# A change to a kernel

A Trainium2 kernel in Tile for eight cores. Each change is traced through the code before it is run; then its result is given, and at the end why.

## The reference

~~~python
import numpy as np
import jax
import jax.numpy as jnp
def _softmax(x, axis=-1):
    return jax.nn.softmax(x, axis=axis)
def _gelu(x):
    return jax.nn.gelu(x, approximate=True)
def _silu(x):
    return jax.nn.silu(x)
def _sigmoid(x):
    return jax.nn.sigmoid(x)
def _layernorm(x, axis=-1, eps=1e-05):
    m = jnp.mean(x, axis=axis, keepdims=True)
    v = jnp.var(x, axis=axis, keepdims=True)
    return (x - m) / jnp.sqrt(v + eps)
def _scatter_add(tgt, idx, src, axis=0):
    return tgt.at[idx].add(src)
def _segment_sum(src, seg, n):
    return jax.ops.segment_sum(src, seg, n)
kernel_name = 'mk_flamingo_gated_d1_seqx_r4_1dc17b'
def setup_float32(seed: int=0):
    np.random.seed(seed)
    _w = jnp.asarray
    def _rec_inputs():
        import jax
        import jax.numpy as jnp
        _rk = jax.random.key(0)
        x = -0.0002928 + 1 * jax.random.normal(jax.random.fold_in(_rk, 1), (4, 1024, 256), jnp.float32)
        _lenS = 1024 - jax.random.randint(jax.random.fold_in(_rk, 7), (4,), 0, max(1, 1024 // 4) + 1, jnp.int32)
        _lenS2 = 77 - jax.random.randint(jax.random.fold_in(_rk, 8), (4,), 0, max(1, 77 // 4) + 1, jnp.int32)
        _ctx_1024P = jax.random.normal(jax.random.fold_in(_rk, 11), (4, 16, 256), jnp.float32)
        _ctx_1024c = jax.random.dirichlet(jax.random.fold_in(_rk, 511), 0.3 * jnp.ones((16,), jnp.float32), (4, 77))
        _ctx_1024t = jnp.einsum('bsk,bkd->bsd', _ctx_1024c, _ctx_1024P)
        _ctx_1024t = _ctx_1024t * jax.lax.rsqrt(jnp.mean(jnp.square(_ctx_1024t)) + 1e-12) * 0.953939
        ctx_1024 = -1.39393e-06 + 0.999914 * (_ctx_1024t + 0.3 * jax.random.normal(jax.random.fold_in(_rk, 611), (4, 77, 256), jnp.float32))
        _g = jax.random.normal(jax.random.fold_in(_rk, 9001), (2, 1), jnp.float32)
        _g = jnp.sign(_g) * jnp.maximum(jnp.abs(_g), 1.0) + (_g == 0) * 1.0
        g_xattn = _g[0]
        g_ffn = _g[1]
        return (x, ctx_1024, g_xattn, g_ffn)
    x, ctx_1024, g_xattn, g_ffn = _rec_inputs()
    def _L0_xattn_setup():
        import jax, jax.numpy as jnp
        import numpy as np
        import math
        HEADS = 16
        D_MODEL = 256
        D_K = D_MODEL // HEADS
        key = jax.random.key(0)
        ks = jax.random.split(key, 11)
        B, S = (2, 512)
        s = 1.0 / math.sqrt(D_MODEL)
        return {'q': jax.random.normal(ks[0], (B, S, D_MODEL), jnp.float32), 'k': jax.random.normal(ks[1], (B, S, D_MODEL), jnp.float32), 'v': jax.random.normal(ks[2], (B, S, D_MODEL), jnp.float32), 'Wq': jax.random.normal(ks[3], (D_MODEL, D_MODEL), jnp.float32) * s, 'bq': jax.random.normal(ks[4], (D_MODEL,), jnp.float32) * s, 'Wk': jax.random.normal(ks[5], (D_MODEL, D_MODEL), jnp.float32) * s, 'bk': jax.random.normal(ks[6], (D_MODEL,), jnp.float32) * s, 'Wv': jax.random.normal(ks[7], (D_MODEL, D_MODEL), jnp.float32) * s, 'bv': jax.random.normal(ks[8], (D_MODEL,), jnp.float32) * s, 'Wo': jax.random.normal(ks[9], (D_MODEL, D_MODEL), jnp.float32) * s, 'bo': jax.random.normal(ks[10], (D_MODEL,), jnp.float32) * s}
    _L0_xattn_all = _L0_xattn_setup()
    _L0_xattn_in = {k: v for k, v in _L0_xattn_all.items() if k in ('Wq', 'bq', 'Wk', 'bk', 'Wv', 'bv', 'Wo', 'bo')}
    del _L0_xattn_all
    def _L0_ffn_setup():
        import jax, jax.numpy as jnp
        import numpy as np
        EMBED_DIM = 256
        HIDDEN_DIM = 1024
        NUM_EXPERTS = 8
        TOP_K = 2
        key = jax.random.key(0)
        ks = jax.random.split(key, 4)
        std1 = float(np.sqrt(2.0 / EMBED_DIM))
        std2 = float(np.sqrt(2.0 / HIDDEN_DIM))
        x = jax.random.normal(ks[0], (1, 512, EMBED_DIM), dtype=jnp.float32)
        w_router = jax.random.normal(ks[1], (EMBED_DIM, NUM_EXPERTS), dtype=jnp.float32) * 0.02
        w1 = jax.random.normal(ks[2], (NUM_EXPERTS, EMBED_DIM, HIDDEN_DIM), dtype=jnp.float32) * std1
        b1 = jnp.zeros((NUM_EXPERTS, HIDDEN_DIM), dtype=jnp.float32)
        w2 = jax.random.normal(ks[3], (NUM_EXPERTS, HIDDEN_DIM, EMBED_DIM), dtype=jnp.float32) * std2
        b2 = jnp.zeros((NUM_EXPERTS, EMBED_DIM), dtype=jnp.float32)
        return {'x': x, 'w_router': w_router, 'w1': w1, 'b1': b1, 'w2': w2, 'b2': b2}
    _L0_ffn_all = _L0_ffn_setup()
    _L0_ffn_in = {k: v for k, v in _L0_ffn_all.items() if k in ('w_router', 'w1', 'b1', 'w2', 'b2')}
    del _L0_ffn_all
    return {'x': x, 'ctx_1024': ctx_1024, 'g_xattn': g_xattn, 'g_ffn': g_ffn, 'L0_xattn_Wq': _L0_xattn_in['Wq'], 'L0_xattn_bq': _L0_xattn_in['bq'], 'L0_xattn_Wk': _L0_xattn_in['Wk'], 'L0_xattn_bk': _L0_xattn_in['bk'], 'L0_xattn_Wv': _L0_xattn_in['Wv'], 'L0_xattn_bv': _L0_xattn_in['bv'], 'L0_xattn_Wo': _L0_xattn_in['Wo'], 'L0_xattn_bo': _L0_xattn_in['bo'], 'L0_ffn_w_router': _L0_ffn_in['w_router'], 'L0_ffn_w1': _L0_ffn_in['w1'], 'L0_ffn_b1': _L0_ffn_in['b1'], 'L0_ffn_w2': _L0_ffn_in['w2'], 'L0_ffn_b2': _L0_ffn_in['b2']}
def reference_float32(x, ctx_1024, g_xattn, g_ffn, L0_xattn_Wq, L0_xattn_bq, L0_xattn_Wk, L0_xattn_bk, L0_xattn_Wv, L0_xattn_bv, L0_xattn_Wo, L0_xattn_bo, L0_ffn_w_router, L0_ffn_w1, L0_ffn_b1, L0_ffn_w2, L0_ffn_b2):
    import jax
    import jax.numpy as jnp
    def _L0_xattn_ref(q, k, v, Wq, bq, Wk, bk, Wv, bv, Wo, bo):
        import jax, jax.numpy as jnp
        import numpy as np
        import math
        HEADS = 16
        D_MODEL = 256
        D_K = D_MODEL // HEADS
        B, S, _ = q.shape
        def proj(x, W, b):
            y = x @ W.T + b
            return y.reshape(B, -1, HEADS, D_K).transpose(0, 2, 1, 3)
        qh, kh, vh = (proj(q, Wq, bq), proj(k, Wk, bk), proj(v, Wv, bv))
        scores = jnp.abs(jnp.einsum('bhsd,bhtd->bhst', qh, kh) / math.sqrt(D_K))
        attn = jax.nn.softmax(scores, axis=-1)
        out = jnp.einsum('bhst,bhtd->bhsd', attn, vh)
        concat = out.transpose(0, 2, 1, 3).reshape(B, S, D_MODEL)
        return concat @ Wo.T + bo
    def _L0_ffn_ref(x, w_router, w1, b1, w2, b2):
        import jax, jax.numpy as jnp
        import numpy as np
        EMBED_DIM = 256
        HIDDEN_DIM = 1024
        NUM_EXPERTS = 8
        TOP_K = 2
        orig_shape = x.shape
        xf = x.reshape(-1, EMBED_DIM)
        logits = xf @ w_router
        probs = jax.nn.softmax(logits, axis=-1)
        topk_w, topk_idx = jax.lax.top_k(probs, TOP_K)
        mask = jax.nn.one_hot(topk_idx, NUM_EXPERTS, dtype=xf.dtype)
        weights = jnp.sum(topk_w[..., None] * mask, axis=1)
        h = jnp.einsum('te,ieh->tih', xf, w1) + b1
        h = jax.nn.gelu(h)
        out = jnp.einsum('tih,ihe->tie', h, w2) + b2
        out = jnp.sum(out * weights[..., None], axis=1)
        return out.reshape(orig_shape)
    x = x + jnp.tanh(g_xattn[0]) * _L0_xattn_ref(_layernorm(x, axis=-1), ctx_1024, ctx_1024, L0_xattn_Wq, L0_xattn_bq, L0_xattn_Wk, L0_xattn_bk, L0_xattn_Wv, L0_xattn_bv, L0_xattn_Wo, L0_xattn_bo)
    x = x + jnp.tanh(g_ffn[0]) * _L0_ffn_ref(_layernorm(x, axis=-1), L0_ffn_w_router, L0_ffn_w1, L0_ffn_b1, L0_ffn_w2, L0_ffn_b2)
    return x
_drawn_inputs = setup_float32
def setup_float32(seed=0):
    import zlib
    import numpy as np
    out = dict(_drawn_inputs(seed))
    spreads = {'L0_ffn_b1': (0.0, 0.376), 'L0_ffn_b2': (0.0, 0.384)}
    factors = {}
    for name, (base, spread) in spreads.items():
        noise = np.random.default_rng([zlib.crc32(name.encode()), seed]).standard_normal(out[name].shape)
        drawn = base * np.exp(spread * noise) if base else spread * noise
        out[name] = jnp.asarray(drawn.astype(out[name].dtype))
    for name, factor in factors.items():
        out[name] = (out[name] * factor).astype(out[name].dtype)
    return out
def setup_inputs():
    return {k: jnp.asarray(v).astype(jnp.bfloat16) for k, v in setup_float32(0).items()}
def reference(**inputs):
    out = reference_float32(**{k: v.astype(jnp.float32) for k, v in inputs.items()})
    return jax.tree.map(lambda v: v.astype(jnp.bfloat16), out)
~~~

## The kernel

This version passes the check below.

~~~python
import numpy as np
import ml_dtypes
from concourse import mybir, bass
from concourse.libnrt import PhysicalAddress, get_dma_mask_from_physical, logical_to_physical_core_id
F32 = mybir.dt.float32
BF = mybir.dt.bfloat16
I32 = mybir.dt.int32
U32 = mybir.dt.uint32
AF = mybir.ActivationFunctionType
ALU = mybir.AluOpType
AX = mybir.AxisListType
NG = 2
TT = 2
G = 256
CAP = 256
R = 5
def input_shard_spec():
    return {
        "x": (("core_a", "core_b"), "hbm", None),
        "ctx_1024": (("core_a", "core_b"), None, None),
    }
def _consts():
    ident = np.eye(128, dtype=np.float32)
    iota1 = np.tile(np.arange(1, 257, dtype=np.float32), (128, 1))
    tri = np.triu(np.ones((128, 128), np.float32), 1)
    ones = np.ones((128, 128), np.float32)
    mk = (np.arange(128)[:, None] // 16 == np.arange(8)[None, :]).astype(np.float32)
    r = np.arange(640)
    head = np.where(r < 616, r // 77, -1)
    mv = (head[:, None] == np.arange(128)[None, :] // 16).astype(np.float32)
    md = (head[:, None] == np.arange(8)[None, :]).astype(np.float32)
    mvo = np.concatenate([mv, md], 1).reshape(5, 128, 136).transpose(1, 0, 2).reshape(128, 680)
    i8 = np.tile(np.arange(8, dtype=np.float32), (128, 1))
    rest = np.concatenate([iota1, tri, ones, mvo, i8], 1)
    return np.concatenate([ident, mk], 1).astype(ml_dtypes.bfloat16), rest.astype(ml_dtypes.bfloat16)
def kernel(tc, ins, outs):
    nc = tc.nc
    V = nc.vector
    S = nc.scalar
    T = nc.tensor
    PL = nc.gpsimd
    out = outs[0]
    ET = mybir.EngineType
    id_np, rest_np = _consts()
    id_d = nc.inline_tensor(id_np, "k_ident")
    rest_d = nc.inline_tensor(rest_np, "k_rest")
    CW = rest_np.shape[1]
    with (
        tc.sbuf_pool(name="sb", bufs=1) as sb,
        tc.sbuf_pool(name="rot", bufs=2) as rot,
        tc.sbuf_pool(name="rot3", bufs=4) as rot3,
        tc.sbuf_pool(name="fb", bufs=1) as fb,
        tc.psum_pool(name="ps", bufs=1) as ps,
        tc.manual_schedule(engines={ET.PE, ET.Activation, ET.DVE}),
    ):
        banks = [ps.tile([128, 512], F32, name=f"bk{i}") for i in range(8)]
        use = {"list": list(range(8)), "i": 0}
        def phase(lst):
            use["list"], use["i"] = lst, 0
        def view(b, shape, dt):
            n = int(np.prod(shape[1:]))
            ap = banks[b][:] if dt == F32 else banks[b][:].bitcast(dt)
            ap = ap[:, 0:n]
            return ap.rearrange("p (a b) -> p a b", a=shape[1]) if len(shape) == 3 else ap
        def pb(shape, dt):
            b = use["list"][use["i"] % len(use["list"])]
            use["i"] += 1
            return view(b, shape, dt)
        zb = sb.tile([128, 512], BF, name="zb")
        V.memset(zb[:], 0.0)
        mhalf = sb.tile([128, TT], F32, name="mhalf")
        V.memset(mhalf[:], -0.5)
        def busy(n):
            for _ in range(n):
                T.matmul(banks[7][:], lhsT=zb[:, 0:128], rhs=zb[:], start=True, stop=True)
        busy(7)
        x_sb = sb.tile([128, 4, 256], BF, name="x_sb")
        xv = ins["x"][:, :, :].flatten().rearrange("(p t f) -> p t f", p=128, t=4)
        wnat = {}
        for nm in ("Wk", "Wq", "Wv", "Wo"):
            wnat[nm] = sb.tile([128, 2, 256], BF, name=f"{nm}_nat")
        def ldw(nm, eng):
            eng.dma_start(out=wnat[nm][:], in_=ins[f"L0_xattn_{nm}"][:, :].rearrange("(a p) f -> p a f", p=128))
        brow = sb.tile([8, 128], BF, name="brow")
        brow_src = {}
        def ldb(i, eng):
            nm = ("bq", "bk", "bv", "bo")[i]
            eng.dma_start(out=brow[2 * i : 2 * i + 2, :], in_=ins[f"L0_xattn_{nm}"][:].rearrange("(a p) -> a p", a=2))
        c1_sb = sb.tile([128, 136], BF, name="c1_sb")
        ctx_sb = sb.tile([77, 256], BF, name="ctx_sb")
        c_sb = sb.tile([128, CW], BF, name="c_sb")
        g_b = sb.tile([128, 2], BF, name="g_b")
        bo_b = sb.tile([128, 256], BF, name="bo_b")
        wr = sb.tile([128, 2, 8], BF, name="wr")
        nc.scalar.dma_start(out=c1_sb[:], in_=id_d[:, :])
        nc.sync.dma_start(out=x_sb[:, 0:2, :], in_=xv[:, 0:2, :])
        ldb(1, PL)
        nc.scalar.dma_start(out=ctx_sb[:], in_=ins["ctx_1024"][0, :, :])
        ldw("Wk", nc.sync)
        ldb(0, PL)
        ldw("Wq", nc.sync)
        ldb(2, PL)
        ldb(3, PL)
        nc.sync.dma_start(out=x_sb[:, 2:4, :], in_=xv[:, 2:4, :])
        ldw("Wv", nc.sync)
        nc.sync.dma_start(out=c_sb[:], in_=rest_d[:, :])
        PL.dma_start(out=g_b[:, 0:1], in_=ins["g_xattn"][:].partition_broadcast(128))
        PL.dma_start(out=g_b[:, 1:2], in_=ins["g_ffn"][:].partition_broadcast(128))
        ldw("Wo", nc.sync)
        nc.sync.dma_start(out=wr[:], in_=ins["L0_ffn_w_router"][:, :].rearrange("(a p) f -> p a f", p=128))
        nc.sync.dma_start(out=bo_b[:], in_=ins["L0_xattn_bo"][:].partition_broadcast(128))
        warm = sb.tile([128, 2], F32, name="warm")
        S.activation(warm[:], zb[:, 0:2], AF.Exp)
        ident = c1_sb[:, 0:128]
        mk = c1_sb[:, 128:136]
        kblk = sb.tile([128, 2, 640], BF, name="kblk")
        ctxr = sb.tile([128, 2, 640], BF, name="ctxr")
        b1p = sb.tile([128, 1024], BF, name="b1p")
        b2p = sb.tile([128, 256], BF, name="b2p")
        PL.memset(ctxr[:, :, 616:640], 0.0)
        PL.memset(kblk[:, :, 616:640], 0.0)
        PL.memset(b1p[:], 0.0)
        PL.memset(b2p[:], 0.0)
        nc.sync.dma_start(out=b1p[0:8, :], in_=ins["L0_ffn_b1"][:, :])
        nc.sync.dma_start(out=b2p[0:8, :], in_=ins["L0_ffn_b2"][:, :])
        w1a = sb.tile([128, 8, 2, 1024], BF, name="w1a")
        w2a = sb.tile([128, 8, 8, 256], BF, name="w2a")
        w1 = [w1a[:, e] for e in range(8)]
        w2 = [w2a[:, e] for e in range(8)]
        for e in range(8):
            nc.sync.dma_start(out=w1[e], in_=ins["L0_ffn_w1"][e, :, :].rearrange("(a p) f -> p a f", p=128))
            nc.sync.dma_start(out=w2[e], in_=ins["L0_ffn_w2"][e, :, :].rearrange("(a p) f -> p a f", p=128))
        o = 0
        iota1 = c_sb[:, o : o + 256]; o += 256
        tri = c_sb[:, o : o + 128]; o += 128
        ones = c_sb[:, o : o + 128]; o += 128
        mvo = c_sb[:, o : o + 680].rearrange("p (r f) -> p r f", r=5); o += 680
        iota8 = c_sb[:, o : o + 8]; o += 8
        xg = [sb.tile([128, 2, CAP], BF, name=f"xg{i}") for i in range(2)]
        hT = [sb.tile([128, 8, CAP], BF, name=f"hT{i}") for i in range(2)]
        oTa = sb.tile([128, 8 * NG, 2, CAP], BF, name="oTa")
        oT = [oTa[:, i] for i in range(8 * NG)]
        every = sb.tile([128, 8, 1024], BF, name="every")
        def fills():
            for i in range(0, 8 * NG, 2):
                PL.memset(oTa[:, i : i + 2].rearrange("p i f c -> p (i f c)").bitcast(F32), 0.0)
        wT = {nm: sb.tile([128, 2, 256], BF, name=f"{nm}T") for nm in ("Wk", "Wv", "Wq", "Wo")}
        def wtrans(nm, eng=None):
            pt = pb([128, 2, 256], BF)
            for k in range(2):
                for a in range(2):
                    T.transpose(pt[:, k, a * 128 : (a + 1) * 128], wnat[nm][:, a, k * 128 : (k + 1) * 128], ident)
            (V.tensor_copy if eng is V else S.copy)(wT[nm][:], pt[:])
        x1 = sb.tile([128, 4, 256], F32, name="x1")
        xp = sb.tile([128, 4, 256], F32, name="xp")
        xn2b = sb.tile([128, 4, 256], BF, name="xn2b")
        P = sb.tile([128, 4, 8, CAP], BF, name="P")
        fin = sb.tile([128, 4, 256], BF, name="fin")
        cnt = sb.tile([1, NG, 9], I32, name="cnt")
        okc = sb.tile([1, NG], I32, name="okc")
        shift = sb.tile([128, 1], F32, name="shift")
        V.memset(shift[:], -64.0)
        st = {}
        gl = sb.tile([128, 1], BF, name="gl")
        gf = sb.tile([128, 2], F32, name="gf")
        tgx = gf[:, 0:1]
        tgf = gf[:, 1:2]
        bf32 = sb.tile([128, 8], F32, name="bf32")
        bcol = sb.tile([128, 8], BF, name="bcol")
        vo = sb.tile([128, 2, R, 136], BF, name="vo")
        def prep_g1():
            V.tensor_scalar(gf[:], g_b[:], 40.0, None, ALU.min)
            S.activation(gf[:], gf[:], AF.Exp, scale=2.0)
        def prep_g2():
            V.tensor_scalar(gf[:], gf[:], 1.0, None, ALU.add)
            V.reciprocal(gf[:], gf[:])
            V.tensor_scalar(gf[:], gf[:], -2.0, 1.0, ALU.mult, ALU.add)
        kept = {}
        def per_group(g, shape, dt, name):
            if (g, name) not in kept:
                kept[g, name] = sb.tile(shape, dt, name=f"{name}{g}")
            return kept[g, name]
        def rstd_pool(var, tag, g):
            y = per_group(g, [128, TT], F32, f"y{tag}")
            V.tensor_scalar(y[:], var, 1e-5, None, ALU.add)
            PL.tensor_tensor(y[:], y[:], mhalf[:], ALU.pow)
            return y
        def prep_ctx():
            pt = pb([128, 2, 128], BF)
            for k in range(2):
                T.transpose(pt[:, k, 0:77], ctx_sb[:, k * 128 : (k + 1) * 128], ident[0:77, 0:77])
            for k in range(2):
                V.tensor_copy(
                    ctxr[:, k, 0:616].rearrange("p (h t) -> p h t", h=8),
                    pt[:, k, 0:77].unsqueeze(1).to_broadcast([128, 8, 77]),
                )
        def prep_bias():
            pt = pb([128, 8], BF)
            T.transpose(pt[:], brow[:], ident[0:8, 0:8])
            S.copy(bf32[:], pt[:])
            S.copy(bcol[:], pt[:])
        def prep_k():
            kps = pb([128, 2, 128], F32)
            for a in range(2):
                for k in range(2):
                    T.matmul(kps[:, a, 0:77], lhsT=wT["Wk"][:, k, a * 128 : (a + 1) * 128], rhs=ctxr[:, k, 0:77], start=(k == 0), stop=(k == 1))
            st["kps"] = kps
        def prep_kb(a):
            V.scalar_tensor_tensor(
                kblk[:, a, 0:616].rearrange("p (h t) -> p h t", h=8),
                st["kps"][:, a, 0:77].unsqueeze(1).to_broadcast([128, 8, 77]),
                bf32[:, 2 + a : 3 + a],
                mk.unsqueeze(2).to_broadcast([128, 8, 77]),
                ALU.add, ALU.mult,
            )
        def prep_v_mm(a):
            for p, (r0, rn) in enumerate(((0, 4), (4, 1))):
                vps = pb([128, 4, 128], F32)
                for r in range(r0, r0 + rn):
                    for k in range(2):
                        T.matmul(vps[:, r - r0, :], lhsT=ctxr[:, k, r * 128 : (r + 1) * 128], rhs=wT["Wv"][:, k, a * 128 : (a + 1) * 128], start=(k == 0), stop=(k == 1))
                st["vps", a, p] = vps
        def prep_v_ev(a):
            for p, (r0, rn) in enumerate(((0, 4), (4, 1))):
                V.tensor_tensor(vo[:, a, r0 : r0 + rn, 0:128], st["vps", a, p][:, 0:rn, :], mvo[:, r0 : r0 + rn, 0:128], ALU.mult)
        b1c = sb.tile([128, 8, 8], F32, name="b1c")
        def prep_b1():
            pt = pb([128, 8, 128], BF)
            for m in range(8):
                T.transpose(pt[:, m, :], b1p[:, m * 128 : (m + 1) * 128], ident)
            S.copy(b1c[:], pt[:, :, 0:8])
        def prep_c():
            cps = pb([128, 256], F32)
            for k in range(2):
                T.matmul(cps[:], lhsT=bcol[:, 4 + k : 5 + k].to_broadcast([128, 128]), rhs=wT["Wo"][:, k, :], start=(k == 0), stop=(k == 1))
            crow = sb.tile([128, 256], F32, name="crow")
            V.tensor_tensor(crow[:], cps[:], bo_b[:], ALU.add)
            PL.tensor_scalar(crow[:], crow[:], tgx, None, ALU.mult)
            for t in range(4):
                PL.tensor_tensor(xp[:, t, :], crow[:], x_sb[:, t, :], ALU.add)
        worh = sb.tile([128, 2, 8], BF, name="worh")
        worl = sb.tile([128, 2, 8], BF, name="worl")
        swr = sb.tile([128, 8], F32, name="swr")
        cwr = sb.tile([128, 8], F32, name="cwr")
        def prep_r1():
            rps = pb([128, 4, 8], F32)
            for j in range(2):
                for k in range(2):
                    T.matmul(rps[:, j, :], lhsT=wnat["Wo"][:, k, j * 128 : (j + 1) * 128], rhs=wr[:, k, :], start=(k == 0), stop=(k == 1))
            worf = sb.tile([128, 2, 8], F32, name="worf")
            V.tensor_scalar(worf[:], rps[:, 0:2, :], tgx, None, ALU.mult)
            V.tensor_copy(worh[:], worf[:])
            V.tensor_tensor(worl[:], worf[:], worh[:], ALU.subtract)
        def prep_r2():
            rps2 = pb([128, 3, 8], F32)
            for k in range(2):
                T.matmul(rps2[:, 0, :], lhsT=ones, rhs=wr[:, k, :], start=(k == 0), stop=(k == 1))
            for k in range(2):
                T.matmul(rps2[:, 1, :], lhsT=bcol[:, 6 + k : 7 + k].to_broadcast([128, 128]), rhs=wr[:, k, :], start=(k == 0), stop=(k == 1))
            for k in range(2):
                for i, w in enumerate((worh, worl)):
                    T.matmul(rps2[:, 2, :], lhsT=bcol[:, 4 + k : 5 + k].to_broadcast([128, 128]), rhs=w[:, k, :], start=(k == 0 and i == 0), stop=(k == 1 and i == 1))
            cw0 = sb.tile([128, 8], F32, name="cw0")
            V.tensor_copy(swr[:], rps2[:, 0, :])
            V.tensor_copy(cw0[:], rps2[:, 1, :])
            V.scalar_tensor_tensor(cwr[:], cw0[:], tgx, rps2[:, 2, :], ALU.mult, ALU.add)
        def a_ln(g):
            t0 = g * TT
            stt = rot.tile([128, TT, 6], F32, name="st")
            mv = rot.tile([128, TT, 2], F32, name="mv")
            for t in range(TT):
                V.bn_stats(stt[:, t, :], x_sb[:, t0 + t, :])
            for t in range(TT):
                V.bn_aggr(mv[:, t, :], stt[:, t, :])
            st["mv", g] = mv
            st["rs", g] = rstd_pool(mv[:, :, 1], "a", g)
        def a_xn(g):
            t0 = g * TT
            mv, rs = st["mv", g], st["rs", g]
            xn = rot.tile([128, TT, 256], BF, name="xn")
            for t in range(TT):
                V.tensor_scalar(xn[:, t, :], x_sb[:, t0 + t, :], mv[:, t, 0:1], rs[:, t : t + 1], ALU.subtract, ALU.mult)
            st["xn", g] = xn
        def a_xnT(g):
            xn = st["xn", g]
            xnT = rot.tile([128, 2, G], BF, name="xnT")
            pt = pb([128, 2, G], BF)
            for t in range(TT):
                for k in range(2):
                    T.transpose(pt[:, k, t * 128 : (t + 1) * 128], xn[:, t, k * 128 : (k + 1) * 128], ident)
            V.tensor_copy(xnT[:], pt[:])
            st["xnT", g] = xnT
        def a_q(g):
            xnT = st["xnT", g]
            qps = pb([128, 2, G], F32)
            for a in range(2):
                for k in range(2):
                    T.matmul(qps[:, a, :], lhsT=wT["Wq"][:, k, a * 128 : (a + 1) * 128], rhs=xnT[:, k, :], start=(k == 0), stop=(k == 1))
            st["qps", g] = qps
            st["qT", g] = rot.tile([128, 2, G], BF, name="qT")
            st["E", g] = rot.tile([128, 10, G], BF, name="E")
        def a_qe(g, a, eng):
            if eng is V:
                V.tensor_scalar(st["qT", g][:, a, :], st["qps", g][:, a, :], bf32[:, a : a + 1], None, ALU.add)
            else:
                S.activation(st["qT", g][:, a, :], st["qps", g][:, a, :], AF.Identity, bias=bf32[:, a : a + 1])
        def a_s(g, j):
            qT = st["qT", g]
            sp = pb([128, 2, G], F32)
            for i in range(2):
                a, r = divmod(2 * j + i, 5)
                T.matmul(sp[:, i, :], lhsT=kblk[:, a, r * 128 : (r + 1) * 128], rhs=qT[:, a, :], start=True, stop=True)
            st["sp", g, j] = sp
        def a_abs(g, j, eng):
            ab = rot3.tile([128, 2, G], F32, name="ab")
            sp = st["sp", g, j]
            if eng is S:
                S.activation(ab[:], sp[:], AF.Abs)
            else:
                V.tensor_scalar(ab[:].bitcast(I32), sp[:].bitcast(I32), 0x7FFFFFFF, None, ALU.bitwise_and)
            st["ab", g, j] = ab
        def a_exp(g, j):
            S.activation(st["E", g][:, 2 * j : 2 * j + 2, :], st["ab", g, j][:], AF.Exp, scale=0.25, bias=shift[:])
        def a_xT(g, eng):
            t0 = g * TT
            xT = rot.tile([128, 2, G], BF, name="xT")
            pt = pb([128, 2, G], BF)
            for k in range(2):
                for t in range(TT):
                    T.transpose(pt[:, k, t * 128 : (t + 1) * 128], x_sb[:, t0 + t, k * 128 : (k + 1) * 128], ident)
            (V.tensor_copy if eng is V else S.copy)(xT[:], pt[:])
            st["xT", g] = xT
        def a_av(g, t):
            E = st["E", g]
            av = pb([128, 2, 136], F32)
            for a in range(2):
                for r in range(R):
                    T.matmul(av[:, a, :], lhsT=E[:, a * 5 + r, t * 128 : (t + 1) * 128], rhs=vo[:, a, r, :], start=(r == 0), stop=(r == 4))
            st["av", g, t] = av
            if t == 0:
                st["at", g] = rot.tile([128, TT, 256], BF, name="at")
        def a_norm(g, t):
            av = st["av", g, t]
            if t == 0:
                st["rd", g] = rot.tile([128, TT, 2, 8], F32, name="rd")
            rd = st["rd", g][:, t]
            V.reciprocal(rd, av[:, :, 128:136])
            V.tensor_tensor(
                st["at", g][:, t, :].rearrange("p (a h d) -> p a h d", a=2, h=8),
                av[:, :, 0:128].rearrange("p a (h d) -> p a h d", h=8),
                rd.unsqueeze(3).to_broadcast([128, 2, 8, 16]),
                ALU.mult,
            )
        def a_ok(g):
            fl = per_group(g, [128, TT * 16], BF, "fl")
            V.tensor_scalar(fl[:], st["rd", g][:].rearrange("p t a h -> p (t a h)"), 1e-30, 0.0, ALU.is_ge, ALU.is_equal)
            st["fl", g] = fl
        def a_atT(g, eng):
            at = st["at", g]
            atT = per_group(g, [128, 2, G], BF, "atT")
            pt = pb([128, 2, G], BF)
            for t in range(TT):
                for k in range(2):
                    T.transpose(pt[:, k, t * 128 : (t + 1) * 128], at[:, t, k * 128 : (k + 1) * 128], ident)
            (V.tensor_copy if eng is V else S.copy)(atT[:], pt[:])
            st["atT", g] = atT
        def a_o(g):
            xT, atT = st["xT", g], st["atT", g]
            op = pb([128, TT, 256], F32)
            for t in range(TT):
                for k in range(2):
                    T.matmul(op[:, t, :], lhsT=atT[:, k, t * 128 : (t + 1) * 128], rhs=wT["Wo"][:, k, :], start=(k == 0), stop=(k == 1))
            st["op", g] = op
            lp = pb([128, TT, 8], F32)
            for t in range(TT):
                ts = slice(t * 128, (t + 1) * 128)
                mm = [(xT, wr), (atT, worh), (atT, worl)]
                for i, (l_, r_) in enumerate(mm):
                    for k in range(2):
                        T.matmul(lp[:, t, :], lhsT=l_[:, k, ts], rhs=r_[:, k, :], start=(i == 0 and k == 0), stop=(i == 2 and k == 1))
            st["lp", g] = lp
        def a_x1(g):
            t0 = g * TT
            V.scalar_tensor_tensor(x1[:, t0 : t0 + TT, :], st["op", g][:], tgx, xp[:, t0 : t0 + TT, :], ALU.mult, ALU.add)
        def a_u(g):
            u = per_group(g, [128, TT, 8], F32, "u")
            V.tensor_tensor(u[:], st["lp", g][:], cwr[:].unsqueeze(1).to_broadcast([128, TT, 8]), ALU.add)
            st["u", g] = u
        def a_ln2(g):
            t0 = g * TT
            st2 = per_group(g, [128, TT, 6], F32, "st2")
            mv2 = per_group(g, [128, TT, 2], F32, "mv2")
            for t in range(TT):
                V.bn_stats(st2[:, t, :], x1[:, t0 + t, :])
            for t in range(TT):
                V.bn_aggr(mv2[:, t, :], st2[:, t, :])
            st["mv2", g] = mv2
            st["rs2", g] = rstd_pool(mv2[:, :, 1], "b", g)
            nm2 = per_group(g, [128, TT], F32, "nm2")
            V.tensor_scalar(nm2[:], mv2[:, :, 0], -1.0, None, ALU.mult)
            st["nm2", g] = nm2
        def a_top2(g):
            u, nm2 = st["u", g], st["nm2", g]
            m8 = per_group(g, [128, TT, 8], F32, "m8")
            i8 = per_group(g, [128, TT, 8], U32, "i8")
            for t in range(TT):
                V.scalar_tensor_tensor(u[:, t, :], swr[:], nm2[:, t : t + 1], u[:, t, :], ALU.mult, ALU.add)
            for t in range(TT):
                V.max(m8[:, t, :], u[:, t, :])
            for t in range(TT):
                V.max_index(i8[:, t, :], m8[:, t, :], u[:, t, :])
            mask = per_group(g, [128, TT, 8], BF, "mask")
            m12 = per_group(g, [128, TT, 2, 8], BF, "m12")
            V.tensor_tensor(m12[:], iota8.unsqueeze(1).unsqueeze(1).to_broadcast([128, TT, 2, 8]), i8[:, :, 0:2].unsqueeze(3).to_broadcast([128, TT, 2, 8]), ALU.is_equal)
            V.tensor_tensor(mask[:], m12[:, :, 0, :], m12[:, :, 1, :], ALU.add)
            st["m12", g] = m12
            st["m8", g] = m8
            st["mask", g] = mask
        def a_pos_mm(g):
            pp = pb([128, 3, 8], F32)
            m12 = st["m12", g]
            for w, terms in ((0, ((ones, 0), (ones, 1))), (2, ((ones, 0), (tri, 1))), (1, ((tri, 0),))):
                mm = [(l_, m12[:, t, c, :]) for l_, t in terms for c in range(2)]
                for i, (l_, r_) in enumerate(mm):
                    T.matmul(pp[:, w, :], lhsT=l_, rhs=r_, start=(i == 0), stop=(i == len(mm) - 1))
            st["pp", g] = pp
        def a_nmr(g):
            nmr = per_group(g, [128, TT], F32, "nmr")
            V.tensor_tensor(nmr[:], st["nm2", g][:], st["rs2", g][:], ALU.mult)
            st["nmr", g] = nmr
        def a_xn2(g, t, eng):
            t0 = g * TT
            mv2, rs2 = st["mv2", g], st["rs2", g]
            if eng is S:
                S.activation(xn2b[:, t0 + t, :], x1[:, t0 + t, :], AF.Identity, bias=st["nmr", g][:, t : t + 1], scale=rs2[:, t : t + 1])
            else:
                V.tensor_scalar(xn2b[:, t0 + t, :], x1[:, t0 + t, :], mv2[:, t, 0:1], rs2[:, t : t + 1], ALU.subtract, ALU.mult)
        def a_pos(g):
            pp = st["pp", g]
            V.tensor_scalar(cnt[0:1, g, 0:8], pp[0:1, 0, :], 1.0, None, ALU.max)
            V.tensor_reduce(cnt[0:1, g, 8:9], pp[0:1, 0, :], AX.X, ALU.max)
            pos = per_group(g, [128, TT, 8], F32, "pos")
            V.scalar_tensor_tensor(pos[:], pp[:, 1:3, :], 1.0, st["mask", g][:], ALU.add, ALU.mult)
            st["pos", g] = pos
        big = sb.tile([1, NG, 8], U32, name="big")
        def a_big(g):
            c8 = per_group(g, [1, 8], F32, "c8")
            V.max(c8[:], st["pp", g][0:1, 0, :])
            V.max_index(big[0:1, g, :], c8[:], st["pp", g][0:1, 0, :])
        def a_d(g):
            d = per_group(g, [128, TT, 8], F32, "d")
            for t in range(TT):
                V.tensor_scalar(d[:, t, :], st["u", g][:, t, :], st["m8", g][:, t, 0:1], st["rs2", g][:, t : t + 1], ALU.subtract, ALU.mult)
            th = per_group(g, [128, TT, 8], F32, "th")
            S.activation(th[:], d[:], AF.Tanh, scale=0.5)
            st["th", g] = th
        def a_gate(g):
            th = st["th", g]
            ea = per_group(g, [128, TT, 8], F32, "ea")
            eb = per_group(g, [128, TT, 8], F32, "eb")
            V.tensor_scalar(eb[:], th[:], -1.0, 1.0, ALU.mult, ALU.add)
            V.reciprocal(eb[:], eb[:])
            V.scalar_tensor_tensor(ea[:], th[:], 1.0, eb[:], ALU.add, ALU.mult)
            sm = per_group(g, [128, TT], F32, "sm")
            V.tensor_reduce(sm[:], ea[:], AX.X, ALU.add)
            V.reciprocal(sm[:], sm[:])
            V.tensor_scalar(sm[:], sm[:], tgf, None, ALU.mult)
            gate = per_group(g, [128, TT, 8], BF, "gate")
            for t in range(TT):
                V.scalar_tensor_tensor(gate[:, t, :], ea[:, t, :], sm[:, t : t + 1], st["mask", g][:, t, :], ALU.mult, ALU.mult)
            st["gate", g] = gate
        vsr = [V.shape_register(e) for e in range(16)]
        def a_P(g, e):
            t0 = g * TT
            vr = vsr[8 * g + e]
            for t in range(TT):
                if 8 * g + e == 0:
                    V.tensor_scalar(P[:, t0 + t, e, :], iota1, st["pos", g][:, t, e : e + 1], None, ALU.is_equal)
                    continue
                V.tensor_scalar(P[:, t0 + t, e, :].shape_from_register(vr), iota1.shape_from_register(vr), st["pos", g][:, t, e : e + 1], None, ALU.is_equal)
        xps = view(5, [128, 2, CAP], F32)
        ops = view(6, [128, 2, CAP], F32)
        yps = view(7, [128, TT, 256], F32)
        hb = {"i": 0}
        psr = [T.shape_register(e) for e in range(16)]
        zsr = [T.shape_register(16 + e) for e in range(16)]
        asr = [S.shape_register(e) for e in range(16)]
        asr1 = [S.shape_register(16 + e) for e in range(16)]
        def a_true(g):
            qT = st["qT", g]
            ab = fb.tile([128, 8, 77], F32, name="fab")
            mx = fb.tile([128, 8], F32, name="fmx")
            Eb = fb.tile([128, 640], BF, name="fE")
            EbT = fb.tile([128, R, 128], BF, name="fET")
            rf = fb.tile([128, 8], F32, name="frd")
            V.memset(Eb[:, 616:640], 0.0)
            for t in range(TT):
                for a in range(2):
                    for c in range(2):
                        sp = view(3 + c, [128, 308], F32)
                        T.matmul(sp, lhsT=qT[:, a, t * 128 : (t + 1) * 128], rhs=kblk[:, a, c * 308 : c * 308 + 308], start=True, stop=True)
                        S.activation(ab[:, 4 * c : 4 * c + 4, :], sp.rearrange("p (h t) -> p h t", h=4), AF.Abs)
                    V.tensor_reduce(mx[:], ab[:], AX.X, ALU.max)
                    V.tensor_tensor(ab[:], ab[:], mx[:].unsqueeze(2).to_broadcast([128, 8, 77]), ALU.subtract)
                    S.activation(Eb[:, 0:616].rearrange("p (h t) -> p h t", h=8), ab[:], AF.Exp, scale=0.25)
                    pt = view(5, [128, R, 128], BF)
                    for r in range(R):
                        T.transpose(pt[:, r, :], Eb[:, r * 128 : (r + 1) * 128], ident)
                    V.tensor_copy(EbT[:], pt)
                    av = view(6, [128, 136], F32)
                    for r in range(R):
                        T.matmul(av[:, :], lhsT=EbT[:, r, :], rhs=vo[:, a, r, :], start=(r == 0), stop=(r == R - 1))
                    V.reciprocal(rf[:], av[:, 128:136])
                    V.tensor_tensor(
                        st["at", g][:, t, a * 128 : (a + 1) * 128].rearrange("p (h d) -> p h d", h=8),
                        av[:, 0:128].rearrange("p (h d) -> p h d", h=8),
                        rf[:].unsqueeze(2).to_broadcast([128, 8, 16]),
                        ALU.mult,
                    )
            pt = view(5, [128, 2, G], BF)
            for t in range(TT):
                for k in range(2):
                    T.transpose(pt[:, k, t * 128 : (t + 1) * 128], st["at", g][:, t, k * 128 : (k + 1) * 128], ident)
            V.tensor_copy(st["atT", g][:], pt)
        def a_ok_mm(g):
            okp = pb([128, TT * 16], F32)
            T.matmul(okp[0:1, :], lhsT=ones[:, 0:1], rhs=st["fl", g][:], start=True, stop=True)
            V.tensor_reduce(okc[0:1, g : g + 1], okp[0:1, :], AX.X, ALU.max)
        def a_guard(g):
            bad = nc.values_load(okc[0:1, g : g + 1], engines=(ET.PE, ET.Activation, ET.DVE), min_val=0, max_val=128, skip_runtime_bounds_check_because="counts 0/1 flags of 128 partitions")
            with tc.If(bad > 0):
                a_true(g)
                if g == 1:
                    S.activation(gl[:], zb[:, 0:1], AF.Gelu_apprx_tanh)
        why = "counts are clamped to >= 1 or >= 128 and, like the 0/1 flags, are sums over at most 256"
        def shapes_v(vs, g):
            for q in range(2):
                V.move_shape(vsr[8 * g + 4 * q : 8 * g + 4 * q + 4], [[(1, vs[4 * q + i]), (1, 1), (1, 1), (1, 1)] for i in range(4)])
        def shapes_pa(vs, g):
            for q in range(2):
                r = slice(8 * g + 4 * q, 8 * g + 4 * q + 4)
                T.move_shape(psr[r], [[(1, vs[4 * q + i]), (1, 1), (1, 1), (1, 1)] for i in range(4)])
                T.move_shape(zsr[r], [[(0, vs[4 * q + i]), (1, 1), (1, 1), (1, 1)] for i in range(4)])
                S.move_shape(asr1[r], [[(1, vs[4 * q + i]), (1, 1), (1, 1), (1, 1)] for i in range(4)])
                S.move_shape(asr[r], [[(1, vs[4 * q + i]), (CAP, 2), (1, 1), (1, 1)] for i in range(4)])
        def load(ap, engines, lo):
            return nc.values_load_multi_w_load_instructions(ap, engines=engines, min_val=lo, max_val=CAP, skip_runtime_bounds_check_because=why)[1]
        def counts(g):
            vs = load(cnt[0:1, g, :], (ET.PE, ET.Activation, ET.DVE), 1)
            st["most", g] = vs[8]
            shapes_v(vs[:8], g)
            shapes_pa(vs[:8], g)
        def m_over(g):
            es = nc.values_load_multi_w_load_instructions(big[0:1, g, 0:3], engines=(ET.PE,), min_val=0, max_val=7, skip_runtime_bounds_check_because="indices into 8 counts")[1]
            t0 = g * TT
            Sw = [fb.tile([128, 256], BF, name=f"Sw{j}") for j in range(3)]
            gw = fb.tile([128, 3], F32, name="gw")
            Ow = [fb.tile([128, 256], BF, name=f"Ow{j}") for j in range(3)]
            bk = [view((3, 4, 5)[j], [128, 512], F32) for j in range(3)]
            for j in range(3):
                e1 = bass.ds(es[j], 1)
                sv, ots = bk[j][:, 0:128].bitcast(BF), bk[j][:, 256:384].bitcast(BF)
                for t in range(TT):
                    T.transpose(sv[:, t * 128 : (t + 1) * 128], P[:, t0 + t, e1, 128:256].rearrange("p a b -> p (a b)"), ident)
                for t in range(TT):
                    T.matmul(bk[j][:, 128:129], lhsT=P[:, t0 + t, e1, 128:256].rearrange("p a b -> p (a b)"), rhs=st["gate", g][:, t, e1], start=(t == 0), stop=(t == TT - 1))
                for f in range(2):
                    T.transpose(ots[:, f * 128 : (f + 1) * 128], oTa[:, bass.ds(es[j] + 8 * g, 1), f, 128:256].rearrange("p a b -> p (a b)"), ident)
            for j in range(3):
                sv, ots = bk[j][:, 0:128].bitcast(BF), bk[j][:, 256:384].bitcast(BF)
                V.tensor_copy(gw[:, j : j + 1], bk[j][:, 128:129])
                V.tensor_copy(Sw[j][:], sv)
                V.tensor_scalar(Ow[j][:], ots, gw[:, j : j + 1], None, ALU.mult)
            for j in range(3):
                for t in range(TT):
                    T.matmul(yps[:, t, :], lhsT=Sw[j][:, t * 128 : (t + 1) * 128], rhs=Ow[j][:], start=False, stop=False, skip_group_check=True)
        def rare(g):
            with tc.If(st["most", g] > 128):
                m_over(g)
        def m_gather(i):
            g, e = divmod(i, 8)
            t0 = g * TT
            pr, ar = psr[i], asr[i]
            for k in range(2):
                for t in range(TT):
                    T.matmul(xps[:, k, :].shape_from_register(pr), lhsT=xn2b[:, t0 + t, k * 128 : (k + 1) * 128], rhs=P[:, t0 + t, e, :].shape_from_register(pr), start=(t == 0), stop=(t == TT - 1))
            S.activation(xg[i % 2][:].shape_from_register(ar), xps[:].shape_from_register(ar), AF.Identity)
        def m_w1(i):
            g, e = divmod(i, 8)
            b = i % 2
            pr, ar = psr[i], asr[i]
            for m2_ in range(4):
                hl = (3, 4) if i < 6 else (3, 4, 0)
                hp = view(hl[hb["i"] % len(hl)], [128, 2, CAP], F32)
                hb["i"] += 1
                on_act = m2_ % 2 == 1
                for mi in range(2):
                    m = m2_ * 2 + mi
                    if not on_act:
                        T.matmul(hp[:, mi, :].shape_from_register(pr), lhsT=b1p[:, m * 128 : (m + 1) * 128], rhs=ident[:, e : e + 1].to_broadcast([128, CAP]).shape_from_register(zsr[i]), start=True, stop=False)
                    for k in range(2):
                        T.matmul(hp[:, mi, :].shape_from_register(pr), lhsT=w1[e][:, k, m * 128 : (m + 1) * 128], rhs=xg[b][:, k, :].shape_from_register(pr), start=(on_act and k == 0), stop=(k == 1))
                if on_act:
                    for mi in range(2):
                        m = m2_ * 2 + mi
                        S.activation(hT[b][:, m, :].shape_from_register(asr1[i]), hp[:, mi, :].shape_from_register(asr1[i]), AF.Gelu_apprx_tanh, bias=b1c[:, m, e : e + 1])
                    continue
                S.activation(hT[b][:, 2 * m2_ : 2 * m2_ + 2, :].shape_from_register(ar), hp[:].shape_from_register(ar), AF.Gelu_apprx_tanh)
        def m_w2(i):
            g, e = divmod(i, 8)
            b = i % 2
            pr, ar = psr[i], asr[i]
            for f in range(2):
                T.matmul(ops[:, f, :].shape_from_register(pr), lhsT=b2p[:, f * 128 : (f + 1) * 128], rhs=ident[:, e : e + 1].to_broadcast([128, CAP]).shape_from_register(zsr[i]), start=True, stop=False)
                for m in range(8):
                    T.matmul(ops[:, f, :].shape_from_register(pr), lhsT=w2[e][:, m, f * 128 : (f + 1) * 128], rhs=hT[b][:, m, :].shape_from_register(pr), start=False, stop=(m == 7))
            S.activation(oT[i].shape_from_register(ar), ops[:].shape_from_register(ar), AF.Identity)
        def m_S(i):
            g, e = divmod(i, 8)
            t0 = g * TT
            sps = view(2, [128, 512], F32)
            sv = sps[:, 0:128].bitcast(BF)
            for t in range(TT):
                T.transpose(sv[:, t * 128 : (t + 1) * 128], P[:, t0 + t, e, 0:128], ident)
            for t in range(TT):
                T.matmul(sps[:, 128:129], lhsT=P[:, t0 + t, e, 0:128], rhs=st["gate", g][:, t, e : e + 1], start=(t == 0), stop=(t == TT - 1))
            Sm = rot3.tile([128, 256], BF, name="Sm")
            gs = rot3.tile([128, 1], F32, name="gs")
            V.tensor_copy(Sm[:], sv)
            V.tensor_copy(gs[:], sps[:, 128:129])
            st["S", i] = Sm
            st["gs", i] = gs
        def m_oT(i):
            ots = (view(2, [128, 512], F32)[:, 256:384] if i < 5 else view(1, [128, 512], F32)[:, 0:128]).bitcast(BF)
            for f in range(2):
                T.transpose(ots[:, f * 128 : (f + 1) * 128], oT[i][:, f, 0:128], ident)
            O = rot.tile([128, 256], BF, name="O")
            V.tensor_scalar(O[:], ots[:], st["gs", i][:], None, ALU.mult)
            st["O", i] = O
        def m_scatter(i):
            e = i % 8
            if e == 0:
                T.matmul(yps[:].rearrange("p a b -> p (a b)"), lhsT=ident, rhs=zb[:], start=True, stop=False, skip_group_check=True)
            for t in range(TT):
                T.matmul(yps[:, t, :], lhsT=st["S", i][:, t * 128 : (t + 1) * 128], rhs=st["O", i][:], start=False, stop=(e == 7), skip_group_check=True)
        def m_fin(g):
            t0 = g * TT
            V.tensor_tensor(fin[:, t0 : t0 + TT, :], yps[:], x1[:, t0 : t0 + TT, :], ALU.add)
        a_ln(0)
        prep_ctx()
        prep_bias()
        wtrans("Wk")
        wtrans("Wq")
        busy(2)
        a_xn(0)
        prep_k()
        prep_g1()
        prep_kb(0)
        a_xnT(0)
        busy(2)
        a_ln(1)
        for t in range(2 * TT):
            PL.memset(P[:, t].rearrange("p e c -> p (e c)").bitcast(F32), 0.0)
        a_q(0)
        a_qe(0, 0, V)
        a_qe(0, 1, S)
        busy(2)
        prep_kb(1)
        a_s(0, 0)
        a_s(0, 1)
        wtrans("Wv")
        a_abs(0, 0, S)
        a_exp(0, 0)
        a_abs(0, 1, V)
        a_s(0, 2)
        a_s(0, 3)
        a_exp(0, 1)
        a_abs(0, 2, V)
        a_s(0, 4)
        prep_v_mm(0)
        for a in range(2):
            PL.tensor_copy(vo[:, a, :, 128:136], mvo[:, :, 128:136])
        a_abs(0, 3, V)
        a_exp(0, 2)
        prep_v_ev(0)
        a_xn(1)
        a_exp(0, 3)
        a_abs(0, 4, S)
        prep_v_mm(1)
        prep_v_ev(1)
        a_exp(0, 4)
        a_xnT(1)
        wtrans("Wo", V)
        busy(3)
        a_q(1)
        a_av(0, 0)
        prep_g2()
        a_norm(0, 0)
        a_av(0, 1)
        a_qe(1, 1, S)
        a_qe(1, 0, S)
        a_norm(0, 1)
        prep_c()
        prep_r1()
        a_xT(0, V)
        phase([0, 1, 2])
        phase([7])
        a_ok(0)
        a_ok_mm(0)
        phase([0, 1, 2])
        a_s(1, 0)
        a_abs(1, 0, V)
        a_s(1, 1)
        a_abs(1, 1, S)
        phase([3, 4, 5, 6])
        a_atT(0, V)
        a_exp(1, 0)
        phase([0, 1, 2])
        a_s(1, 2)
        phase([5, 6])
        prep_r2()
        phase([3, 4])
        a_guard(0)
        a_o(0)
        a_abs(1, 2, S)
        a_exp(1, 1)
        a_x1(0)
        a_u(0)
        phase([0, 1, 2])
        prep_b1()
        a_s(1, 3)
        a_s(1, 4)
        a_abs(1, 3, S)
        a_exp(1, 2)
        phase([5, 6])
        a_xT(1, S)
        busy(3)
        a_ln2(0)
        a_abs(1, 4, S)
        a_exp(1, 3)
        a_exp(1, 4)
        S.activation(gl[:], st["E", 1][:, 9, 0:1], AF.Gelu_apprx_tanh)
        a_top2(0)
        phase([3, 4])
        a_pos_mm(0)
        busy(3)
        a_nmr(0)
        a_xn2(0, 0, V)
        a_pos(0)
        a_P(0, 0)
        a_xn2(0, 1, V)
        counts(0)
        a_P(0, 1)
        a_P(0, 2)
        phase([0, 1])
        fills()
        for r in range(8):
            PL.memset(every[:, r, :].bitcast(F32), 0.0)
        ov = out[:, :, :].flatten().rearrange("(r p f) -> p r f", r=8, p=128)
        recvs = []
        with tc.collective(replica_groups=[list(range(8))], shared_outs=[every[:]], sems=2) as cc:
            def send(g):
                cols = slice(g * 512, g * 512 + 512)
                for arm in tc.SwitchCoreId([ET.Pool], n=256):
                    rank = arm.logical % 8
                    root = logical_to_physical_core_id(arm.logical - rank, arm.node_id_4 & 1, trn_type="TRN2")
                    pa = PhysicalAddress.from_phys(root)
                    if rank == 0:
                        cc.wait_entry_barrier(synchronizes=[every[:, :, cols]])
                        cc.wait_inc(cc.sems[g], sum(recv_counts(arm)), acquire=[every[:, :, cols]])
                    else:
                        cc.remote_dma(
                            every[:, rank, cols], fin[:, 2 * g : 2 * g + 2, :].rearrange("p t f -> p (t f)"),
                            remote_sem=cc.sems[g], pid=pa.pnc, routing_id=pa.rid,
                            dma_engine_mask=get_dma_mask_from_physical(arm.pa.phys, root),
                        )
            def recv_counts(arm):
                base = arm.logical - arm.logical % 8
                ph = [logical_to_physical_core_id(base + r, arm.node_id_4 & 1, trn_type="TRN2") for r in range(8)]
                return [bin(get_dma_mask_from_physical(p, ph[0])).count("1") for p in ph[1:]]
            def store(g):
                cols = slice(g * 512, g * 512 + 512)
                nc.sync.dma_start(out=ov[:, 1:8, cols], in_=every[:, 1:8, cols])
                nc.sync.dma_start(out=ov[:, 0, cols], in_=fin[:, 2 * g : 2 * g + 2, :].rearrange("p t f -> p (t f)"))
            N = 8 * NG
            m_gather(0)
            a_big(0)
            a_d(0)
            a_gate(0)
            for i in range(N + 2):
                if i < N:
                    m_w1(i)
                    m_S(i)
                    if i + 3 < N:
                        a_P((i + 3) // 8, (i + 3) % 8)
                if i + 1 < N:
                    m_gather(i + 1)
                if i > 1:
                    if (i - 2) % 8 == 7:
                        rare((i - 2) // 8)
                    m_oT(i - 2)
                if 0 < i <= N:
                    m_w2(i - 1)
                if i > 1:
                    m_scatter(i - 2)
                    if (i - 2) % 8 == 7:
                        m_fin((i - 2) // 8)
                        send((i - 2) // 8)
                if i == 0:
                    a_av(1, 0)
                    a_av(1, 1)
                    a_norm(1, 0)
                    a_norm(1, 1)
                    a_ok(1)
                    a_ok_mm(1)
                if i == 1:
                    a_atT(1, V)
                    a_guard(1)
                if i == 2:
                    a_o(1)
                    a_x1(1)
                    a_u(1)
                    a_ln2(1)
                if i == 3:
                    a_top2(1)
                    a_nmr(1)
                if i == 4:
                    a_pos_mm(1)
                    a_pos(1)
                    a_xn2(1, 0, V)
                    a_xn2(1, 1, V)
                    counts(1)
                    a_big(1)
                    a_d(1)
                if i == 5:
                    a_gate(1)
            for g in range(NG):
                store(g)
~~~

## The check

Each version is built for the chip and then run in the instruction-level simulator with its race detector on. The run must end, and the outputs must be finite and agree with the reference within bounds. A version can fail by a data race, a semaphore race, a deadlock, NaN or inf, wrong values, a read of memory that it has not written, or a refusal by the build. The simulator fills memory that was never written with NaN and refuses most reads of bytes that still belong to an earlier tile. Tile gives a tile its slot at its first write; tiles of one tag take their slots in the order in which the code first writes them, while other ready work may be reordered; a deadlock over slots is found when the kernel is built.

## Change 1, to the kernel above

~~~diff
--- before.py
+++ after.py
@@ -646,6 +646,7 @@
         def m_fin(g):
             t0 = g * TT
             V.tensor_tensor(fin[:, t0 : t0 + TT, :], yps[:], x1[:, t0 : t0 + TT, :], ALU.add)
+        phase([0, 1, 2, 3, 4, 5, 6])
         a_ln(0)
         prep_ctx()
         prep_bias()
@@ -657,87 +658,93 @@
         prep_g1()
         prep_kb(0)
         a_xnT(0)
-        busy(2)
+        a_xT(0, S)
         a_ln(1)
         for t in range(2 * TT):
             PL.memset(P[:, t].rearrange("p e c -> p (e c)").bitcast(F32), 0.0)
+        a_xT(1, S)
         a_q(0)
         a_qe(0, 0, V)
         a_qe(0, 1, S)
         busy(2)
         prep_kb(1)
+        phase([3, 4, 5, 6, 0, 1, 2, 7])
         a_s(0, 0)
         a_s(0, 1)
+        a_abs(0, 0, S)
+        a_abs(0, 1, V)
+        a_exp(0, 0)
         wtrans("Wv")
-        a_abs(0, 0, S)
-        a_exp(0, 0)
-        a_abs(0, 1, V)
         a_s(0, 2)
         a_s(0, 3)
+        a_s(0, 4)
         a_exp(0, 1)
         a_abs(0, 2, V)
-        a_s(0, 4)
         prep_v_mm(0)
         for a in range(2):
             PL.tensor_copy(vo[:, a, :, 128:136], mvo[:, :, 128:136])
         a_abs(0, 3, V)
         a_exp(0, 2)
+        a_abs(0, 4, V)
+        a_exp(0, 3)
         prep_v_ev(0)
-        a_xn(1)
-        a_exp(0, 3)
-        a_abs(0, 4, S)
         prep_v_mm(1)
         prep_v_ev(1)
         a_exp(0, 4)
-        a_xnT(1)
-        wtrans("Wo", V)
+        phase([0])
+        wtrans("Wo")
         busy(3)
-        a_q(1)
+        a_xn(1)
+        phase([5, 6])
         a_av(0, 0)
         prep_g2()
+        phase([3])
+        a_xnT(1)
+        phase([6])
+        a_av(0, 1)
         a_norm(0, 0)
-        a_av(0, 1)
+        phase([4])
+        a_q(1)
+        a_qe(1, 0, S)
         a_qe(1, 1, S)
-        a_qe(1, 0, S)
-        a_norm(0, 1)
+        phase([2, 7])
         prep_c()
         prep_r1()
-        a_xT(0, V)
+        a_norm(0, 1)
+        a_ok(0)
         phase([0, 1, 2])
+        a_s(1, 0)
+        phase([3, 4, 5, 6])
+        a_atT(0, V)
         phase([7])
-        a_ok(0)
         a_ok_mm(0)
         phase([0, 1, 2])
-        a_s(1, 0)
-        a_abs(1, 0, V)
         a_s(1, 1)
-        a_abs(1, 1, S)
-        phase([3, 4, 5, 6])
-        a_atT(0, V)
+        a_abs(1, 0, S)
         a_exp(1, 0)
+        phase([5, 6])
+        prep_r2()
         phase([0, 1, 2])
         a_s(1, 2)
-        phase([5, 6])
-        prep_r2()
         phase([3, 4])
         a_guard(0)
         a_o(0)
-        a_abs(1, 2, S)
+        a_abs(1, 1, S)
         a_exp(1, 1)
         a_x1(0)
         a_u(0)
         phase([0, 1, 2])
+        a_s(1, 3)
+        a_abs(1, 2, S)
+        a_exp(1, 2)
+        a_s(1, 4)
+        phase([5])
         prep_b1()
-        a_s(1, 3)
-        a_s(1, 4)
-        a_abs(1, 3, S)
-        a_exp(1, 2)
-        phase([5, 6])
-        a_xT(1, S)
         busy(3)
         a_ln2(0)
+        a_abs(1, 3, S)
+        a_exp(1, 3)
         a_abs(1, 4, S)
-        a_exp(1, 3)
         a_exp(1, 4)
         S.activation(gl[:], st["E", 1][:, 9, 0:1], AF.Gelu_apprx_tanh)
         a_top2(0)
~~~

### Trace

1. The diff, hunk by hunk.
- `phase([0, 1, 2, 3, 4, 5, 6])` before `a_ln(0)`: `pb` rotates over seven banks instead of eight.
- `a_xT(0, S)` replaces a `busy(2)`; `a_xT(1, S)` is added before `a_q(0)`. Both write a rot tile `xT`, and each takes one bank.
- `phase([3, 4, 5, 6, 0, 1, 2, 7])` before `a_s(0, 0)`. The abs, exp and score calls of group 0 are reordered, and `a_abs(0, 4)` moves to V.
- `a_xn(1)`, `a_xnT(1)`, `a_q(1)`, `wtrans("Wo")`, `prep_c` and `prep_r1` get explicit one- or two-bank phases.
- `a_s(1, 0)` moves before `a_atT(0, V)`. `a_abs(1, j)` now comes one score call later, and `prep_r2` moves up.
- `a_s(1, 3)` precedes `a_abs(1, 2, S)`. `prep_b1` moves to bank 5, and the late `a_xT` calls are gone.

2. Rule of the banks. `phase` does `use["list"], use["i"] = lst, 0`, so every call restarts at the first entry, even with the same list. `pb` returns a view of the fixed tile `banks[b]`. Tile orders accesses to one bank of one tile by code order, so a reuse here is not a race. A value is lost if the next writer comes before its reader in code order.

3. Banks of the prologue:
- `prep_ctx` 0, `prep_bias` 1, Wk 2, Wq 3, `prep_k` 4, `a_xnT(0)` 5, `a_xT(0)` 6, `a_xT(1)` 0, `a_q(0)` 1.
- Is `kps` in bank 4 still live when the next phase starts? `prep_kb(1)` is its last reader and precedes that phase, so bank 4 is free.
- Bank 0 was emptied by the V copies of `prep_ctx`, bank 1 by the two `S.copy` calls of `prep_bias`.

4. Group 0 scores under `[3, 4, 5, 6, 0, 1, 2, 7]`:
- s(0,0) 3, s(0,1) 4, Wv 5, s(0,2) 6, s(0,3) 0, s(0,4) 1.
- `prep_v_mm(0)` takes 2 and 7, `prep_v_mm(1)` takes 3 and 4.
- Banks 3 and 4 were read by `a_abs(0, 0, S)` and `a_abs(0, 1, V)` earlier. Bank 1 held `qps`, read by both `a_qe(0, ...)` calls.
- Bank 7 is next overwritten by `busy(3)`, after `prep_v_ev(0)`. Group 0 keeps its values.

5. Middle stretch:
- Wo goes to bank 0, after `a_abs(0, 3, V)` read s(0,3) there.
- av(0,0) goes to 5, xnT(1) to 3 after `prep_v_ev(1)`, av(0,1) to 6 after `a_abs(0, 2, V)`, and q(1) to 4.
- `prep_c` takes 2 and `prep_r1` 7, each read within its own function.
- `prep_c` needs `tgx`, written by `prep_g2` above it, and `wT["Wo"]`, written by `wtrans`.
- `a_ok(0)` reads `rd` after both norms. These close.

6. Could the `ab` slots (four) or the two `xT` slots block?
- ab(0,4) is the fifth allocation and needs ab(0,0) released; `a_exp(0, 0)` stands before it.
- Group 1 alternates one abs with one exp, so few tiles are live at once.
- `xT` has only two instances. Every release lies earlier in code order, so no cycle forms.

7. Operands of the moved calls. `a_xT(1, S)` reads `x_sb[:, 2:4]`, loaded by its DMA on `nc.sync`. The Trainium skill's PSUM page lets ScalarE read PSUM at any dtype, so the `S.copy` of a BF view into SBUF is legal.

8. Group 1 scores, by hand, after `a_ok(0)`:
- `phase([0, 1, 2])`, `a_s(1, 0)`: index 0, bank 0.
- `phase([3, 4, 5, 6])`, `a_atT(0, V)`: bank 3. `phase([7])`, `a_ok_mm(0)`: bank 7.
- `phase([0, 1, 2])`, `a_s(1, 1)`: the index is 0 again, so bank 0.
- Only then `a_abs(1, 0, S)`.
Does anything read `st["sp", 1, 0]` between the two score calls? `a_atT` reads `at`, `a_ok_mm` reads `fl`. Nothing reads bank 0. Formerly `a_abs(1, 0, V)` stood directly after `a_s(1, 0)`, and the second score call ran under the same phase, in bank 1.

9. Following that forward. `a_s` covers all 512 columns with two `start=True, stop=True` matmuls of 256 columns each. The Trainium skill's PSUM page says `first_mm` clears the bits and overwrites, so nothing of s(1,0) survives. `a_abs(1, 0, S)` therefore reads s(1,1), and E pair 0 holds exp of pair 1.

10. The rest of the group:
- `phase([0, 1, 2])`, `a_s(1, 2)`: bank 0 again, before `a_abs(1, 1, S)`. Pair 1 gets s(1,2).
- `phase([0, 1, 2])`, `a_s(1, 3)`: bank 0, before `a_abs(1, 2, S)`. Pair 2 gets s(1,3).
- `a_s(1, 4)`: bank 1. `a_abs(1, 3, S)` reads bank 0, which still holds s(1,3): correct. Pair 4 is correct.
So three of the five row pairs, 768 of 1280 rows of E for group 1, carry another pair's scores.

11. Would any mechanism flag this earlier?
- All accesses are to the one tile `bk0`, fully written, so there is no read of another tile's or unwritten data.
- The PE writes run in order and each abs waits for the latest write, so no race or simultaneous bank access follows.
- The values are finite scores, and the denominators come from the same E through the `mvo` columns.

12. Could the guard repair it? `a_ok(1)` tests only `rd` against 1e-30. Denominators made of shifted but ordinary scores do not trip it, so `a_true(1)` is not expected to run.

13. Size of the error. Key rows of most heads get weights from other heads and keys. The result enters `a_x1(1)` scaled by tanh of a gate with |g| >= 1, so at least 0.76 in size, and enters the router logits through `atT`. Top-2 choices then change for tokens of half the core's rows. That is far beyond rounding.

14. Remaining places. `prep_r2` takes bank 5 after `a_norm(0, 0)` and is emptied by V before `prep_b1` reuses it. `a_o(0)` takes 3 and 4, whose readers `a_atT` and `a_qe` are earlier. `a_av(1, ...)` takes 0 and 1 after all abs calls.

15. Weighing. No cycle, race or illegal operand was found. The overwrite of bank 0 before `a_abs(1, 0, S)`, `a_abs(1, 1, S)` and `a_abs(1, 2, S)` is fixed by program order and certain on every schedule. The forecast is finite, wrong outputs for the second token group.

Verdict before the run: it gives wrong values (chance of passing: 3 in 100).

### Result

The version gave wrong values.

~~~text
AssertionError: relative error 1.003009e-01 > 2e-2
assert 0.10030094400070708 < 0.02
~~~

## Trying a fix

Steps 8 to 10 found this: `phase([0, 1, 2])` before `a_s(1, 1)` and `a_s(1, 2)` puts both in `bk0` ahead of `a_abs(1, 0, S)` and `a_abs(1, 1, S)`, and `a_s(1, 3)` overwrites pair 2. The error 1.003009e-01 against 2e-2 fits; banks 1 and 2 are needed.

~~~diff
--- before.py
+++ after.py
@@ -719,5 +719,5 @@
         phase([7])
         a_ok_mm(0)
-        phase([0, 1, 2])
+        phase([1])
         a_s(1, 1)
         a_abs(1, 0, S)
@@ -725,5 +725,5 @@
         phase([5, 6])
         prep_r2()
-        phase([0, 1, 2])
+        phase([2])
         a_s(1, 2)
         phase([3, 4])
~~~

The five score pairs of group 1 now take banks 0, 1, 2, 0, 1. `a_s(1, 3)` follows `a_abs(1, 0, S)`, and `a_s(1, 4)` follows `a_abs(1, 1, S)`, so each pair is read first. Bank 1 was emptied by `a_abs(0, 4, V)` and bank 2 by `prep_c`. No tile or slot is added. A second value fault hidden by the first is the remaining risk, and it looks small. Chance of passing: 94 in 100.

The patched version passed the check.

The run confirms that the patched version passes the simulator's check; it was not run on a chip. The patch cures the fault: each group 1 score pair is read before its bank is rewritten. The change's call order and its other phases stay, and no wait between engines is added beyond those of bank reuse. No other printed place needs mending. The two hunks ran only together, so neither is proven alone.

## Why change 1 failed

The deciding rule is the code's: a bank view names storage, and the latest earlier write in code order is what gets read.

In the first kernel `a_abs(1, 0, V)` stood before the second score call, which took bank 1 without a restart. `a_abs(1, 1, S)` preceded the next restart's write.

A chip would be harmed too: the Trainium skill's PSUM page has a `first_mm` matmul overwrite, and matmuls complete in program order.

The trace in hindsight. The forecast was right. Steps 8, 9 and 10 decided it, and they hold.

Step 1 misreads the diff in three places, none of which the verdict rests on. `a_s(1, 0)` already stood before `a_atT(0, V)` in the first kernel; what it passed is `a_ok_mm(0)`, while `a_atT(0, V)` moved ahead of `a_s(1, 1)`. Only the abs calls of pairs 0, 1 and 2 come one score call later; those of pairs 3 and 4 followed `a_s(1, 4)` before the change as well. `a_xn(1)` draws no bank, so no phase applies to it.

Step 12 ("is not expected to run") and the size in step 13 were estimates. The result settles the first in part: `a_true(1)` recomputes `at` from `qT` before `a_o(1)`, so it cannot have restored group 1 on every core. The first message is a comparison of values, so no race, deadlock or unwritten read ended that run. The trace named no second fault, and the patched version showed none.

To carry over. When calls or resets are moved in a kernel that hands out fixed PSUM banks by a resettable index, write down the bank of each call after every reset and check that the last reader of its value comes before the next writer of those bytes.
